# A change to a kernel

A Trainium2 kernel in raw Bass. Each change is traced through the code before it is run; then its result is given, and at the end why.

## The inputs

The reference program's inputs, by name, type and shape:

~~~text
L0_attn_x: float32 [1, 4096, 256]
L0_attn_ln_w: float32 [256]
L0_attn_ln_b: float32 [256]
L0_attn_W_in: float32 [256, 768]
L0_attn_conv_w: float32 [384, 3]
L0_attn_A: float32 [16, 16]
L0_attn_Bm: float32 [16, 384]
L0_attn_Cm: float32 [384, 16]
L0_attn_W_out: float32 [384, 256]
L0_ffn_sim_matrix: float32 [256, 16]
L0_ffn_gates: float32 [16]
L0_ffn_q_proj: float32 [16, 256, 128]
L0_ffn_k_proj: float32 [16, 256, 128]
L0_ffn_v_proj: float32 [16, 256, 128]
L0_ffn_o_proj: float32 [16, 128, 256]
L0_c: float32 [1, 256]
L0_wmod: float32 [256, 1536]
~~~

## The kernel

This version passes the check below. Parts that the changes do not touch are left out, as marked.

~~~python
from contextlib import ExitStack
import concourse.bass as bass
from concourse import mybir
F32 = mybir.dt.float32
F32R = mybir.dt.float32r
ALU = mybir.AluOpType
ACT = mybir.ActivationFunctionType
AX_X = mybir.AxisListType.X
def adaln_block_kernel(nc, x, ln_w, ln_b, w_in, conv_w, a_mat, a_mat_t, bm_t, cm_t, w_out,
                       sim, gates, q_proj, k_proj, v_proj, o_proj, cond, wmod, out):
    P = 128
    N, C = x.shape
# ... lines 13 to 15 left out
    S = a_mat.shape[0]
    TAPS = conv_w.shape[1]
    E, _, H = q_proj.shape
    BT = 512
    TT = BT // P
# ... lines 21 to 38 left out
    def upto(i, p, per, k=0):
        return i * (2 * per) + (p * per + k)
    def wait(eng, sem, value):
        if not isinstance(value, int) or value > 0:
            eng.wait_ge(sem, value)
    class Link:
# ... lines 45 to 49 left out
        def done(self, ins):
            ins.then_inc(self.sem, 1)
            self.n += 1
        def wait(self):
            self.eng.wait_ge(self.sem, self.base + self.n)
# ... lines 55 to 67 left out
    with ExitStack() as whole:
        def alloc(stack):
            def sb(name, shape, dt=F32):
                return stack.enter_context(nc.sbuf_tensor(name, shape, dt))
# ... lines 72 to 74 left out
        sb = alloc(whole)
# ... lines 76 to 82 left out
        ps = whole.enter_context(nc.psum_tensor("ps", [P, 8, 512], F32))
# ... lines 84 to 138 left out
        sb = alloc(one)
# ... lines 140 to 293 left out
        PAIRS = E // 2
# ... lines 295 to 315 left out
        with nc.Block() as block:
            @block.sync
            def _(sp):
# ... lines 319 to 390 left out
                def slot(i, p, ahead):
# ... lines 392 to 402 left out
                    if ahead == 0:
                        for g in range(NB - 1):
# ... lines 405 to 422 left out
                            for n in range(*OP_GROUPS[g // 2] if g % 2 else (0, 0)):
                                store_o(n)
                                if n + 3 < PAIRS:
# ... lines 426 to 430 left out
            def _(pool):
# ... lines 432 to 447 left out
                def inv_std(i, p, n):
                    pool.wait_ge(mv_ready, upto(i, p, 2, n + 1))
                    link_a.done(nc.gpsimd.tensor_tensor(var_eps[:, n], mv[:, n, :, 1], eps[:], ALU.add))
# ... lines 451 to 460 left out
                def second_norm(i, p):
                    link_b.block(i, p)
                    pool.wait_ge(mv2_ready, upto(i, p, 1, 1))
                    link_b.done(nc.gpsimd.tensor_tensor(var_eps[:, 2], mv[:, 2, :, 1], eps[:], ALU.add))
                    link_b.wait()
                    nc.gpsimd.tensor_tensor(rs[:, 2], var_eps[:, 2], minus_half[:], ALU.pow).then_inc(rs2_ready, 1)
                def residual(i, p):
# ... lines 468 to 473 left out
                    nc.gpsimd.tensor_tensor(x2, xt, hb, ALU.add).then_inc(r_ready, 1)
# ... lines 475 to 477 left out
                def row_norms(i, p):
# ... lines 479 to 481 left out
                    link_b.done(nc.gpsimd.tensor_scalar(sumsq[:], sumsq[:], 1e-24, None, ALU.max))
# ... lines 483 to 541 left out
            def _(act):
# ... lines 543 to 568 left out
                def data_out(i, p, first=False):
                    wait(act, conv_ready, upto(i, p, 1, 0))
                    wait(act, u_ready, upto(i, p, 1, 0))
                    if first:
                        act.wait_ge(mod_mm, 3)
                        nc.scalar.mul(data[:, :, 0:TAPS - 1], ident[:, 0:FI * (TAPS - 1)].rearrange(
# ... lines 575 to 582 left out
                def evacuate_projection(f0, f1, i, p):
                    for f in range(f0, f1):
                        act.wait_ge(proj_mm, upto(i, p, 2 * FI, f + 1))
                        src = ps[:, X0 + (f + 2) % 3, :]
                        if f < FI:
                            nc.scalar.copy(data[:, f, TAPS - 1:], src)
                            nc.scalar.mul(cv[:, f], src, cw[:, f, TAPS - 1:TAPS]).then_inc(proj_evac, 1)
# ... lines 590 to 661 left out
                data_out(0, 0, first=True)
# ... lines 663 to 717 left out
            def _(dve):
# ... lines 719 to 726 left out
                def stats(src, n, chain):
                    for t in range(TT):
                        ins = nc.vector.bn_stats(bst[:, n, t], src[:, t])
                    chain.done(ins)
# ... lines 731 to 739 left out
                def modulate(dst, src, n, first):
                    for t in range(TT):
                        ins = nc.vector.scalar_tensor_tensor(out=dst[:, t], in0=src[:, t], scalar=mv[:, n, t, 0:1],
                                                             in1=modv[:, first], op0=ALU.subtract, op1=ALU.mult)
                    return ins
                def shift(dst, n, second):
                    for t in range(TT):
                        ins = nc.vector.scalar_tensor_tensor(out=dst[:, t], in0=dst[:, t], scalar=rs[:, n, t:t + 1],
                                                             in1=modv[:, second], op0=ALU.mult, op1=ALU.add)
                    return ins
                def norm_piece(n, i, p):
# ... lines 751 to 754 left out
                    elif n == 1:
                        wait(dve, r_ready, upto(i, p, 1, 0))
                        dve.wait_ge(mv_ready, upto(i, p, 2, 1))
                        link.done(modulate(hb, xt, 0, 1))
                    elif n == 2:
                        link.wait()
                        dve.wait_ge(rs_ready, upto(i, p, 2, 1))
                        link.done(shift(hb, 0, 0))
# ... lines 763 to 769 left out
                def conv_piece(j, i, p):
# ... lines 771 to 775 left out
                    for f in range(FI):
                        ins = nc.vector.scalar_tensor_tensor(out=cv[:, f], in0=data[:, f, j:j + BT],
                                                             scalar=cw[:, f, j:j + 1], in1=cv[:, f],
                                                             op0=ALU.mult, op1=ALU.add)
                    if j < TAPS - 2:
                        taps.done(ins)
                    else:
                        ins.then_inc(conv_ready, 1)
                def carry_in(i, p):
                    dve.wait_ge(scan_in, upto(i, p, 16, 16))
                    dve.wait_ge(carry_mm, upto(i, p, 1, 0))
                    tt(scan_s[0][0:S, 0:1], scan_s[0][0:S, 0:1], ps[0:S, X2, 0:1], ALU.add
                       ).then_inc(carry_added, 1)
                def scan_step(k, i, p):
# ... lines 790 to 792 left out
                    tt(scan_s[(k + 1) % 2][:], scan_s[k % 2][:], ps[:, X0, (k % 2) * GT:(k % 2 + 1) * GT], ALU.add
# ... lines 794 to 805 left out
                def op(ins):
                    more.done(ins)
                out_ps = ps[:, X0:X0 + 2, :].rearrange("p b (t c) -> p (b t) c", c=C)
                def x2_piece(n, i, p):
                    if n == 0:
# ... lines 811 to 813 left out
                        tt(x2, x2, out_ps, ALU.add).then_inc(x2_ready, 1)
# ... lines 815 to 836 left out
                def route_piece(n, i, p):
# ... lines 838 to 864 left out
                    elif n == 4:
                        link.wait()
                        op(nc.vector.scalar_tensor_tensor(out=lg_rest[:], in0=first_hot[:], scalar=-1e30,
                                                          in1=lg[:], op0=ALU.mult, op1=ALU.add))
# ... lines 869 to 880 left out
                    elif n == 7:
                        link.wait()
                        op(tt(pick[:], pick[:], first_hot[:], ALU.add))
# ... lines 884 to 886 left out
                        op(tt(pick[:], pick[:], hard[:], ALU.add))
                    elif n == 8:
# ... lines 889 to 892 left out
                        op(tr(w_sum[:], pick[:], AX_X, ALU.add))
# ... lines 894 to 937 left out
                pre.done(tt(c_sig[:], c_sig[:], c_col[:], ALU.mult))
# ... lines 939 to 941 left out
                pre.done(ins)
                dve.wait_ge(mod_mm, 1)
                ts(modv[:, 1], ps[:, X0, C:2 * C], 1.0, None, ALU.add)
                pre.done(nc.vector.tensor_copy(modv[:, 0], ps[:, X0, 0:C]))
# ... lines 946 to 951 left out
                ts(modv[:, 4], ps[:, X2, 0:C], 1.0, None, ALU.add)
# ... lines 953 to 957 left out
                for blk in (powers[:, 0, pad:], powers_t[:, 0]):
                    ins = tt(blk, blk, ident[:], ALU.add)
# ... lines 960 to 964 left out
                pre.done(tt(sim_sq[:], simt, simt, ALU.mult))
# ... lines 966 to 969 left out
                pre.done(ins)
                pre.wait()
                for n, g in enumerate((2, 5)):
                    nc.vector.scalar_tensor_tensor(out=modv[:, g], in0=modv[:, g], scalar=-1.0,
                                                   in1=modv[:, g], op0=ALU.mult, op1=ALU.max)
                    ins = ts(g_tmp[:, n], g_tmp[:, n], -1.0, None, ALU.add)
                pre.done(ins)
# ... lines 977 to 1024 left out
                def slot(i, p, ahead):
                    c, a = following(i, p), (i + 1, p)
                    dve.wait_ge(w_ready, upto(i, p, 1, 1))
                    for s in range(STEPS):
# ... lines 1029 to 1035 left out
                        else:
                            dve.wait_ge(moe_acc, upto(i, p, STEPS, s))
                            nc.vector.scalar_tensor_tensor(out=dst, in0=src, scalar=w, in1=dst,
                                                           op0=ALU.mult, op1=ALU.add).then_inc(moe_acc, 1)
# ... lines 1040 to 1060 left out
            def _(pe):
# ... lines 1062 to 1101 left out
                def input_term(i, p, first=False):
                    pe.wait_ge(u_ready, upto(i, p, 1, 1))
                    pe.wait_ge(proj_evac, upto(i, p, 2 * FI, 2 * FI))
                    if not first:
# ... lines 1106 to 1116 left out
                def scan_piece(k, i, p, first=False):
# ... lines 1118 to 1120 left out
                    elif first:
# ... lines 1122 to 1188 left out
                pe.wait_ge(bu_ready, 1)
                n2_transposes(0, 1)
                pe.wait_ge(col_ss, 1)
                next_power(8)
                pe.wait_ge(pow_ready, SCAN)
                for k in range(SCAN):
                    scan_piece(k, 0, 0, first=True)
                for f in range(FI):
                    project(f, 0, 1, early=True)
                pe.wait_ge(parts_ready, 1)
                pe.wait_ge(wout_ready, 1)
                pe.wait_ge(proj_evac, 3 * FI)
                y_piece(0, 0, 2)
                out_piece(0, 0)
                for f in range(FI, 2 * FI):
                    project(f, 0, 1, early=True)
                input_term(0, 1, first=True)
                pe.wait_ge(bu_ready, 2)
                h2_transposes(0, 0)
                pe.wait_ge(sn_ready, 1)
                logits_piece(0, 0)
                pe.wait_ge(w_lo_ready, E)
                def slot(i, p, ahead):
                    c, a = following(i, p), (i + 1, p)
                    pe.wait_ge(xlo_ready, upto(i, p, 1, 1))
                    for s in range(STEPS):
                        t, e = divmod(s, E)
                        wait(pe, moe_acc, upto(i, p, STEPS, s - MOE_BANKS + 1))
                        rows = slice(t * P, (t + 1) * P)
                        for k in range(KC):
                            for n, (x_part, w_part) in enumerate(((xt_hi, w_hi), (xt_hi, w_lo), (xt_lo, w_hi))):
                                ins = nc.tensor.matmul(
                                    ps[:, s % MOE_BANKS, 0:H3], x_part[p][:, k, rows],
                                    w_part[:, k, e].rearrange("p t h -> p (t h)"),
                                    start=(k == 0 and n == 0), stop=(k == KC - 1 and n == 2))
                        ins.then_inc(moe_mm, 1)
                        if s == 4 and not (isinstance(i, int) and 2 * i + p == 0):
                            qk_transposes(*before(i, p), TT - 1)
                        if e == 4 and t:
                            qk_transposes(i, p, t - 1)
                        r = s - late(i, p)
                        if ahead:
                            if r == 0:
                                carry_piece(*c)
                            if r in SCAN_AT:
                                scan_piece(SCAN_AT[r], *c)
                            if r == PE_Y:
                                y_piece(*c, ahead)
                            if r == PE_OUT:
                                out_piece(*c)
                            if r == PE_TRANSPOSE_H2:
                                h2_transposes(*c)
                            if r == PE_LOGITS:
                                logits_piece(*c)
                        if ahead >= 2:
                            if r == PE_TRANSPOSE_N2:
                                n2_transposes(*a)
                            if PE_PROJECT <= r < PE_PROJECT + 2 * FI:
                                project(r - PE_PROJECT, *a)
                            if r == PE_BU:
                                input_term(*a)
                        if not ahead and s >= MAX_FROM and (s - MAX_FROM) % 2 == 0 and (s - MAX_FROM) // 2 < MAX_EARLY:
                            max_piece((s - MAX_FROM) // 2)
                    if ahead == 0:
                        qk_transposes(i, p, TT - 1)
                slots(pe, slot)
        one.close()
        three = whole.enter_context(ExitStack())
        sb = alloc(three)
        v_lo = sb("v_lo", [P, NT, H], F32R)
        o_hi = sb("o_hi", [P, E, C], F32R)
        o_lo = sb("o_lo", [P, E, C], F32R)
        PB = 3
        pf = sb("pf", [P, PB, BT])
        p_hi = sb("p_hi", [P, PB, BT], F32R)
        p_lo = sb("p_lo", [P, PB, BT], F32R)
        rest = memory_rest[:]
        p_sum = rest[:, 0:2 * BT].rearrange("p (q n) -> p q n", q=2)
        ot_hi = sb("ot_hi", [P, 2, BT], F32R)
        ot_lo = sb("ot_lo", [P, 2, BT], F32R)
        neg_max = sb("neg_max", [P, TT])
        shift_diag = sb("shift_diag", [P, BT], F32R)
# ... lines 1271 to 1278 stand in the diff
        neg_max_ready = sem("neg_max_ready")
        diag_ready = sem("diag_ready")
        shift_mm = sem("shift_mm")
        shift_ready = sem("shift_ready")
        seeded = sem("seeded")
        act_scaled = sem("act_scaled")
        act_summed = sem("act_summed")
        s_mm = sem("s_mm")
        pf_ready = sem("pf_ready")
        p_hi_ready = sem("p_hi_ready")
        p_lo_ready = sem("p_lo_ready")
        p_summed = sem("p_summed")
        pv_mm = sem("pv_mm")
        sum_mm = sem("sum_mm")
        inv_sum_ready = sem("inv_sum_ready")
        w_out_ready = sem("w_out_ready")
        ot_hi_ready = sem("ot_hi_ready")
        ot_lo_ready = sem("ot_lo_ready")
        o_mm = sem("o_mm")
        y_acc = sem("y_acc")
        yo_ready = sem("yo_ready")
        x2_in = [sem(f"x2_in{t}") for t in range(TT)]
        tail_scaled = sem("tail_scaled")
        tail_summed = sem("tail_summed")
        tail_acc = sem("tail_acc")
        out_done = [sem("out_done0"), sem("out_done1")]
        S_BANK, MAX_BANK, O_BANK, Y_BANK = 0, 2, 3, 5
        MAX_BANKS = (MAX_BANK, 7)
        SUM_BANK = Y_BANK
        MAX_AT, n = {}, 0
        for j in range(NT):
            MAX_AT[j] = [n + m for m in range(2 if j % 3 == 0 else 1) if n + m < NT] if j >= 4 else []
            n += len(MAX_AT[j])
        MAX_DONE = max(j for j in range(NT) if MAX_AT[j]) + 1
        LAG = 2
        assert TT * PAIRS == NT and TT * KG == NT
        TAIL_BANKS = (5, 6, 0, 1, 2, 7)
        act_part = p_sum[:, 0].rearrange("p (a c) -> p a c", a=2)
        class Split:
            def __init__(self, act_pairs):
                self.act_pairs = act_pairs
                self.act_per_tile = len(act_pairs)
                self.dve_first = min(n for n in range(PAIRS) if n not in act_pairs)
                self.adds = 2 * len(act_pairs) - 1
                self.act_per_block = TT * len(act_pairs)
                self.dve_per_block = 2 * (NT - self.act_per_block)
            def by_act(self, j):
                return j % PAIRS in self.act_pairs
            def n_act(self, j):
# ... lines 1328 to 1334 stand in the diff
            start()
            body(0, 0, True, False)
            body(0, 1, False, False)
            with eng.Fori(1, NB // 2 - 1) as i:
                body(i, 0, False, False)
                body(i, 1, False, False)
            body(NB // 2 - 1, 0, False, False)
            body(NB // 2 - 1, 1, False, True)
            finish()
        with nc.Block() as block:
            @block.sync
            def _(sp):
                for g in range(NB):
                    sp.wait_ge(v_out, 32 * (g + 1) * TT if g < NB - 1 else 32 * (NT - TT) + 16 * TT)
                    sp.dma_start(v_lo[:, g * TT:(g + 1) * TT, :].bitcast(F32),
                                 tok_view(v_dram[1])[:, g * TT:(g + 1) * TT, :]).then_inc(vlo_in[g], 16)
                for l, part in enumerate((o_hi, o_lo)):
                    for n in range(3):
                        sp.wait_ge(op_out[n], 32 * len(range(n, PAIRS, 3)))
                    sp.dma_start(part[:].bitcast(F32), o_dram[l]).then_inc(o_in, 16)
                ov = tok_view(out)
                x2v = tok_view(x2_dram)
                def load_x2(i, p, t):
                    sp.dma_start(x2b[:, t:t + 1], x2v[:, tiles(i, p, t), :]).then_inc(x2_in[t], 16)
                def outputs(i, p, last=False):
                    for t in range(TT):
                        sp.wait_ge(yo_ready, upto(i, p, TT, t + 1))
                        sp.dma_start(ov[:, tiles(i, p, t), :], yo[:, t % 2:t % 2 + 1, :]).then_inc(out_done[t % 2], 16)
                        if not last:
                            load_x2(*following(i, p), t)
                for t in range(TT):
                    load_x2(0, 0, t)
                outputs(0, 0)
                outputs(0, 1)
                with sp.Fori(1, NB // 2 - 1) as i:
                    outputs(i, 0)
                    outputs(i, 1)
                outputs(NB // 2 - 1, 0)
                outputs(NB // 2 - 1, 1, last=True)
                for n in range(2):
                    sp.wait_ge(out_done[n], 16 * NB * TT // 2)
            @block.gpsimd
# ... lines 1377 to 1399 stand in the diff
                        pool.wait_ge(pf_ready, upto(i, p, NT, j + 1))
                        if j == 0:
                            wait(pool, sum_mm, upto(i, p, 1, -1))
                            apart(pool)
                            nc.gpsimd.tensor_copy(p_sum[:, p], pf[:, 0]).then_inc(p_summed, 1)
                        else:
                            pool.wait_ge(p_summed, upto(i, p, NT, j))
                            nc.gpsimd.tensor_tensor(p_sum[:, p], p_sum[:, p], pf[:, j % PB], ALU.add
                                                    ).then_inc(p_summed, 1)
                        if not first:
                            if j >= LAG and MAIN.by_act(j - LAG):
                                add_halves(*before(i, p), j - LAG)
                            if j % PAIRS == LAG + 1 and j >= PAIRS:
                                finish_tile(*before(i, p), j // PAIRS - 1)
                    if not first:
                        for j in range(NT - LAG, NT):
                            if MAIN.by_act(j):
                                add_halves(*before(i, p), j)
                        finish_tile(*before(i, p), TT - 1)
                def finish():
                    done = 0
                    for j in range(NT):
                        if not TAIL.by_act(j):
                            continue
                        t, a = j // PAIRS, TAIL.n_act(j)
                        halves = [pf[:, a % PB, n * C:(n + 1) * C] for n in range(2)]
                        total = act_part[:, t % 2]
                        pool.wait_ge(tail_scaled, a + 1)
                        if j % PAIRS == TAIL.act_pairs[0]:
                            wait(pool, yo_ready, NT - TT + t - 1 if t >= 2 else 0)
                            nc.gpsimd.tensor_tensor(total, halves[0], halves[1], ALU.add).then_inc(tail_summed, 1)
                            done += 1
                        else:
                            for n in range(2):
                                pool.wait_ge(tail_summed, done)
                                nc.gpsimd.tensor_tensor(total, total, halves[n], ALU.add).then_inc(tail_summed, 1)
                                done += 1
                def start():
                    for n in range(3):
                        pool.wait_ge(op_out[n], 32 * len(range(n, PAIRS, 3)))
                cycle(pool, start, body, finish)
            @block.scalar
            def _(act):
                def load_q(i, p):
                    queries = bass.ds(i * (2 * BT) + p * BT, BT)
                    for l, q_part in enumerate((q_hi, q_lo)):
                        act.dma_start(q_part[:, p].bitcast(F32), qk_dram[l, :, 0, queries]).then_inc(q_in, 16)
                def build_diag(i, p):
                    act.wait_ge(neg_max_ready, upto(i, p, 1, 1))
                    for t in range(TT):
                        ins = nc.scalar.mul(shift_diag[:, t * P:(t + 1) * P], ident[:], neg_max[:, t:t + 1])
                    ins.then_inc(diag_ready, 1)
                def shift_out(i, p):
                    act.wait_ge(shift_mm, upto(i, p, 1, 1))
                    wait(act, seeded, upto(i, p, NT, 0))
                    nc.scalar.copy(shift_rows[:], ps[:, MAX_BANKS[0], :]).then_inc(shift_ready, 1)
                    act.wait_ge(shift_ready, upto(i, p, 1, 1))
                def seed(j):
                    nc.scalar.copy(ps[:, S_BANK + j % 2, :], shift_rows[:]).then_inc(seeded, 1)
                def scale_half(i, p, j):
                    t, pair = divmod(j, PAIRS)
                    m = MAIN.n_act(j)
                    if j == MAIN.act_pairs[0]:
                        act.wait_ge(w_out_ready, upto(i, p, 1, 1))
# ... lines 1464 to 1470 stand in the diff
                                            w_out_s[:, p, t, e:e + 1])
                    ins.then_inc(act_scaled, 1)
                def start():
                    build_diag(0, 0)
                    shift_out(0, 0)
                    seed(0)
                    seed(1)
                    act.wait_ge(qk_out, 32 * NT)
                def body(i, p, first, last):
                    for j in range(NT):
                        if not last and j == MAX_DONE + 2:
                            build_diag(*following(i, p))
                        if not last and j == NT - 1:
                            shift_out(*following(i, p))
                            act.wait_ge(p_hi_ready, upto(i, p, NT, NT - 1))
                            seed(0)
                        act.wait_ge(s_mm, upto(i, p, NT, j + 1))
                        wait(act, p_summed, upto(i, p, NT, last_user(j)))
                        wait(act, p_lo_ready, upto(i, p, NT, last_user(j)))
                        wait(act, pv_mm, upto(i, p, NT, last_user(j)))
                        buf = j % PB
                        nc.scalar.activation(pf[:, buf], ps[:, S_BANK + j % 2, :], ACT.Exp, scale=SCALE
                                             ).then_inc(pf_ready, 1)
                        nc.scalar.activation(p_hi[:, buf], ps[:, S_BANK + j % 2, :], ACT.Exp, scale=SCALE
                                             ).then_inc(p_hi_ready, 1)
                        if j == 0 and not first and not last:
                            load_q(*following(i, p))
                        if not first and j >= LAG and MAIN.by_act(j - LAG):
                            scale_half(*before(i, p), j - LAG)
                        if j < NT - 2 or j == NT - 1 and not last:
                            act.wait_ge(p_hi_ready, upto(i, p, NT, j + 1))
                            seed((j + 2) % NT)
                    if not first:
                        for j in range(NT - LAG, NT):
                            if MAIN.by_act(j):
                                scale_half(*before(i, p), j)
                    act.wait_ge(pv_mm, upto(i, p, NT, NT))
                    wait(act, o_mm, upto(i, p, NT, -NT))
                    nc.scalar.copy(ot_hi[:, p], ps[:, O_BANK + p, :]).then_inc(ot_hi_ready, 1)
                def finish():
                    act.wait_ge(w_out_ready, NB)
                    act.wait_ge(p_summed, NB * NT)
                    act.wait_ge(p_lo_ready, NB * NT)
                    for j in range(NT):
                        if not TAIL.by_act(j):
                            continue
                        t, a = j // PAIRS, TAIL.n_act(j)
                        act.wait_ge(o_mm, (NB - 1) * NT + j + 1)
                        if a >= PB:
                            tile, of = divmod(a - PB, TAIL.act_per_tile)
                            act.wait_ge(tail_summed, tile * TAIL.adds + 2 * of + 1)
                        for n in range(2):
                            e = 2 * (j % PAIRS) + n
                            ins = nc.scalar.mul(pf[:, a % PB, n * C:(n + 1) * C],
                                                ps[:, TAIL_BANKS[j % len(TAIL_BANKS)], n * C:(n + 1) * C],
                                                w_out_s[:, 1, t, e:e + 1])
                        ins.then_inc(tail_scaled, 1)
                cycle(act, start, body, finish)
            @block.vector
            def _(dve):
                def max_piece(i, p, j):
                    dve.wait_ge(max_mm, upto(i, p, NT, j + 1))
                    t, g = divmod(j, KG)
                    nc.vector.tensor_reduce(mx[:, t, g:g + 1], ps[:, MAX_BANKS[j % 2], :], AX_X, ALU.max
                                            ).then_inc(max_red, 1)
                def max_all(i, p):
                    dve.wait_ge(max_red, upto(i, p, NT, NT))
                    wait(dve, diag_ready, upto(i, p, 1, 0))
                    nc.vector.tensor_reduce(neg_max[:], mx[:], AX_X, ALU.max, negate=True).then_inc(neg_max_ready, 1)
                def start():
                    for t in range(TT):
                        dve.wait_ge(max_mm, NT - TT + t + 1)
                        nc.vector.tensor_reduce(mx[:, t, KG - 1:KG], ps[:, MAX_BANK + t, :], AX_X, ALU.max
                                                ).then_inc(max_red, 1)
                    max_all(0, 0)
                def low_part(i, p, j):
                    dve.wait_ge(p_hi_ready, upto(i, p, NT, j + 1))
                    wait(dve, pv_mm, upto(i, p, NT, last_user(j)))
                    nc.vector.tensor_tensor(p_lo[:, j % PB], pf[:, j % PB], p_hi[:, j % PB].bitcast(F32),
                                            ALU.subtract).then_inc(p_lo_ready, 1)
                def accumulate(i, p, j):
                    t, pair = divmod(j, PAIRS)
                    dve.wait_ge(o_mm, upto(i, p, NT, j + 1))
                    for n in range(2):
                        e = 2 * pair + n
                        src, w = ps[:, Y_BANK + j % 2, n * C:(n + 1) * C], w_out_s[:, p, t, e:e + 1]
                        if pair == MAIN.dve_first and n == 0:
# ... lines 1558 to 1560 left out
                        else:
                            dve.wait_ge(y_acc, upto(i, p, MAIN.dve_per_block, MAIN.n_dve(j) + n))
                            so_far = y[:, t % 2]
                        nc.vector.scalar_tensor_tensor(out=y[:, t % 2], in0=src, scalar=w, in1=so_far,
                                                       op0=ALU.mult, op1=ALU.add).then_inc(y_acc, 1)
# ... lines 1566 to 1576 left out
                def body(i, p, first, last):
                    for j in range(NT + LAG):
# ... lines 1579 to 1585 left out
                        if not first:
# ... lines 1587 to 1590 left out
                            if j >= LAG and not MAIN.by_act(j - LAG):
                                accumulate(*before(i, p), j - LAG)
                def finish():
# ... lines 1594 to 1597 left out
                    def join(t, chain):
                        dve.wait_ge(tail_summed, (t + 1) * TAIL.adds)
                        dve.wait_ge(tail_acc, chain)
                        dve.wait_ge(out_done[t % 2], 16 * ((NT - TT + t) // 2))
                        nc.vector.tensor_tensor(yo[:, t % 2], y[:, t % 2], act_part[:, t % 2], ALU.add
                                                ).then_inc(yo_ready, 1)
                    for j in range(NT):
                        if TAIL.by_act(j):
                            continue
                        t, pair = divmod(j, PAIRS)
                        dve.wait_ge(o_mm, (NB - 1) * NT + j + 1)
                        for n in range(2):
# ... lines 1610 to 1612 left out
                            if pair == TAIL.dve_first and n == 0:
# ... lines 1614 to 1619 left out
                            nc.vector.scalar_tensor_tensor(out=y[:, t % 2], in0=src, scalar=w, in1=so_far,
                                                           op0=ALU.mult, op1=ALU.add).then_inc(tail_acc, 1)
# ... lines 1622 to 1627 left out
            def _(pe):
# ... lines 1629 to 1645 left out
                def values(i, p, j):
# ... lines 1647 to 1649 left out
                    dst, buf = ps[:, O_BANK + p, :], j % PB
# ... lines 1651 to 1653 left out
                def bank_freed(i, p, j):
                    if MAIN.by_act(j - 2):
                        wait(pe, act_scaled, upto(i, p, MAIN.act_per_block, MAIN.n_act(j - 1) if j >= 2 else
                                                  MAIN.n_act(NT + j - 1) - MAIN.act_per_block))
                    else:
                        wait(pe, y_acc, upto(i, p, MAIN.dve_per_block, MAIN.n_dve(j - 1) if j >= 2 else
                                             MAIN.n_dve(NT + j - 1) - MAIN.dve_per_block))
# ... lines 1661 to 1667 left out
                def project(i, p, j, tail=False):
                    t, pair = divmod(j, PAIRS)
# ... lines 1670 to 1672 left out
                    if tail:
                        held = j - len(TAIL_BANKS) + 1
                        if held > 0:
                            wait(pe, tail_acc, TAIL.n_dve(held))
                            wait(pe, tail_scaled, TAIL.n_act(held))
# ... lines 1678 to 1682 left out
                    dst = ps[:, TAIL_BANKS[j % len(TAIL_BANKS)] if tail else Y_BANK + j % 2, :]
# ... lines 1684 to 1696 left out
                def body(i, p, first, last):
                    for j in range(NT + LAG):
                        if first and j % TT == 0 and j < NT:
# ... lines 1700 to 1704 left out
                        if first and j % TT == LAG:
# ... lines 1706 to 1711 left out
                        if not first and j == 1:
                            sums(*before(i, p))
                        if not first and j >= LAG:
# ... lines 1715 to 1719 left out
                    if first:
# ... lines 1721 to 1750 left out
~~~

## The check

Each version is built for the chip and then run in the instruction-level simulator with its race detector on. The run must end, and the outputs must be finite and agree with the reference within bounds. A version can fail by a data race, a semaphore race, a deadlock, NaN or inf, wrong values, a read of memory that it has not written, or a refusal by the build. The simulator fills memory that was never written with NaN and refuses most reads of bytes that still belong to an earlier tile.

## Change 1, to the kernel above

~~~diff
--- before.py
+++ after.py
@@ -1271,8 +1271,9 @@
         shift_rows = sb("shift_rows", [P, BT])
         act_half = sb("act_half", [P, PB, 2, C])
         w_out_s = sb("w_out_s", [P, 2, TT, E])
-        y, yo, act_total = (rest[:, 2 * BT + n * 2 * C:2 * BT + (n + 1) * 2 * C].rearrange("p (a c) -> p a c", a=2)
-                            for n in range(3))
+        act_total = sb("act_total", [P, 2, 2 * C])
+        y, yo = (rest[:, 2 * BT + n * 2 * C:2 * BT + (n + 1) * 2 * C].rearrange("p (a c) -> p a c", a=2)
+                 for n in range(2))
         x2b = sb("x2b", [P, TT, C])
         o_in = sem("o_in")
         vlo_in = [sem(f"vlo_in{g}") for g in range(NB)]
@@ -1328,7 +1329,8 @@
                 return sum(self.by_act(m) for m in range(j))
             def n_dve(self, j):
                 return 2 * (j - self.n_act(j))
-        MAIN, TAIL = Split((1, 4, 6)), Split((0, 2, 4, 6))
+        MAIN, TAIL = Split((0, 2, 4, 6)), Split((0, 2, 4, 6))
+        FOLDS = MAIN.act_per_tile
         def last_user(j):
             return j - PB + 1 if j >= PB else max(m for m in range(NT) if m % PB == j) + 1 - NT
         def cycle(eng, start, body, finish):
@@ -1377,23 +1379,28 @@
             def _(pool):
                 def add_halves(i, p, j):
                     t, m = j // PAIRS, MAIN.n_act(j)
-                    first = j % PAIRS == MAIN.act_pairs[0]
-                    done = upto(i, p, TT * MAIN.adds, t * MAIN.adds + 2 * (m - t * MAIN.act_per_tile) - (not first))
-                    halves = [act_half[:, m % PB, n] for n in range(2)]
+                    of = m - t * MAIN.act_per_tile
+                    done = upto(i, p, TT * FOLDS, t * FOLDS + of - 1)
                     total = act_total[:, t % 2]
+                    scaled = [act_half[:, n % PB].rearrange("p a c -> p (a c)") for n in (m - 1, m)]
+                    if of == 0:
+                        return
                     pool.wait_ge(act_scaled, upto(i, p, MAIN.act_per_block, m + 1))
-                    if first:
+                    if of == 1:
                         wait(pool, yo_ready, upto(i, p, TT, t - 1))
-                        nc.gpsimd.tensor_tensor(total, halves[0], halves[1], ALU.add).then_inc(act_summed, 1)
+                        nc.gpsimd.tensor_tensor(total, scaled[0], scaled[1], ALU.add).then_inc(act_summed, 1)
                     else:
-                        for n in range(2):
-                            pool.wait_ge(act_summed, done + n)
-                            nc.gpsimd.tensor_tensor(total, total, halves[n], ALU.add).then_inc(act_summed, 1)
+                        pool.wait_ge(act_summed, done)
+                        nc.gpsimd.tensor_tensor(total, total, scaled[1], ALU.add).then_inc(act_summed, 1)
+                    if of == MAIN.act_per_tile - 1:
+                        pool.wait_ge(act_summed, done + 1)
+                        nc.gpsimd.tensor_tensor(total[:, 0:C], total[:, 0:C], total[:, C:2 * C], ALU.add
+                                                ).then_inc(act_summed, 1)
                 def finish_tile(i, p, t):
                     pool.wait_ge(y_acc, upto(i, p, MAIN.dve_per_block, MAIN.n_dve((t + 1) * PAIRS)))
-                    pool.wait_ge(act_summed, upto(i, p, TT * MAIN.adds, (t + 1) * MAIN.adds))
+                    pool.wait_ge(act_summed, upto(i, p, TT * FOLDS, (t + 1) * FOLDS))
                     wait(pool, out_done[t % 2], upto(i, p, 16 * TT // 2, 16 * (t // 2)))
-                    nc.gpsimd.tensor_tensor(yo[:, t % 2], y[:, t % 2], act_total[:, t % 2], ALU.add
+                    nc.gpsimd.tensor_tensor(yo[:, t % 2], y[:, t % 2], act_total[:, t % 2, 0:C], ALU.add
                                             ).then_inc(yo_ready, 1)
                 def body(i, p, first, last):
                     for j in range(NT):
@@ -1464,7 +1471,7 @@
                     act.wait_ge(o_mm, upto(i, p, NT, j + 1))
                     held = m - PB
                     tile, of = divmod(held, MAIN.act_per_tile)
-                    wait(act, act_summed, upto(i, p, TT * MAIN.adds, tile * MAIN.adds + 2 * of + 1))
+                    wait(act, act_summed, upto(i, p, TT * FOLDS, tile * FOLDS + max(of, 1)))
                     for n in range(2):
                         e = 2 * pair + n
                         ins = nc.scalar.mul(act_half[:, m % PB, n], ps[:, Y_BANK + j % 2, n * C:(n + 1) * C],
~~~

### Trace

1. The hunks in order.
 - Allocation: `act_total` becomes its own tile `[P, 2, 2 * C]`. `y` and `yo` remain the first two views of `rest`, and `x2b` is allocated after the new tile.
 - Split: `MAIN` goes from `(1, 4, 6)` to `(0, 2, 4, 6)`, with `FOLDS = MAIN.act_per_tile`. This touches every count built from `MAIN`.
 - Pool: `add_halves` adds whole 2C-wide slots and folds once. It touches `act_half`, `act_total`, `act_scaled`, `act_summed` and `yo_ready`. `finish_tile` waits on `FOLDS` counts and reads `act_total[:, t % 2, 0:C]`.
 - Scalar: `scale_half` has a new `act_summed` wait.

2. Sizes. Act pair 6 together with `TT * PAIRS == NT` fits PAIRS = 8, TT = 4, NT = 32. `act_part = p_sum[:, 0]` split in two and used C wide gives C = 256. `act_total` is then 2*512*4 = 4096 bytes per partition. `y` at n=0 and `yo` at n=1 keep their offsets 2*BT and 2*BT+2*C, and the generator yields two items for two names. Does 4 KiB still fit? Printed phase-three tiles, with H = 128 assumed: 48 KiB for `v_lo`, `o_hi`, `o_lo`; 18 for `pf`, `p_hi`, `p_lo`; 8 for `ot_*`; 4 for the shift tiles; 6 for `act_half`; 0.5 for `w_out_s`; 4 for `x2b`; 4 new. That is about 92.5 KiB of roughly 208 usable. The outer tiles are left out, so the total cannot be formed. Growth is small.

3. New addresses. `act_total` and the shifted `x2b` lie over phase-one bytes. `act_total` is first written in body(0, 1), since `add_halves` runs only under `not first`. By then Pool's start has waited on `op_out`, and a whole block of exponentials has passed after `act.wait_ge(qk_out, 32 * NT)`. `x2b` is loaded by sync after its waits on `v_out` and `op_out`. Whether its new bytes overlap a buffer that a `qk_out` store still reads depends on left-out allocations. This stays a residual doubt.

4. Counts of the split. Per tile, pairs 0, 2, 4, 6 give m = 0..3. `act_per_tile` = 4, `act_per_block` = 16, `dve_first` = 1, and `dve_per_block` = 2*(32-16) = 32. For DVE, j=1 gives `n_dve(1)` = 2*(1-1) = 0, so n=0 takes the first branch and n=1 waits for 1. j=3 gives `n_dve` = 2*(3-2) = 2, so it waits for 2 then 3. j=9, the first of tile 1, has `n_dve` = 2*(9-5) = 8, equal to four earlier pairs at two increments. The chain closes.

5. `act_summed` arithmetic. Tile t: of=0 returns. of=1 adds once, reaching 4t+1. of=2 waits `done` = 4t+1 and reaches 4t+2. of=3 waits 4t+2, reaches 4t+3, waits `done + 1` = 4t+3, folds, and reaches 4t+4. Four increments match `FOLDS`, and `finish_tile` waits (t+1)*4. The Trainium skill's GPSIMD page says consecutive Pool instructions are not a barrier between cores; here each read of `total` has a wait on the previous write anyway.

6. Does the of=1 add read both slots validly? `scaled` holds slots (m-1)%3 and m%3. The wait is `act_scaled` at m+1. ACT increments once per pair, on the second multiply, and the skill makes ScalarE's queue strict FIFO. Count m+1 therefore covers both pairs. For m=4 (of=0) nothing is read; for m=5 the slots are 1 and 2. Slot width is 2*256 = 512, equal to `total`. All operands are SBUF, which is legal for GpSimd.

7. Could ACT overwrite a slot before its late read? Pair of=0 is now consumed only at of=1. `scale_half` for m waits for the consumer of m-3. m=3: held 0, of 0, `max(0,1)` gives 1, the add that reads slots 0 and 1. m=4: held 1, count 1. m=5: held 2, count 2. m=6: held 3, count 3, the add (the fold reads only `total`). m=7: held 4, tile 1, count 4+1 = 5. For a new block m=0: divmod(-3, 4) = (-1, 1), count -4+1 = -3, so 16-3 = 13, tile 3's first add. m=1 gives -2 and m=2 gives -1, consuming of=2 and of=3. In the very first block the values are negative integers and `wait` skips them, when no slot holds data. Closed by `tile * FOLDS + max(of, 1)`.

8. `act_total` reuse. The of=1 add of tile t overwrites buffer t%2, last read by `finish_tile` of t-2. Its wait is `yo_ready` at t-1. For t=2 that is 1, meaning tile 0 done. For t=0 it is -1 relative, so the previous block's tile 2 is done. The upper half was read by a fold that `finish_tile` itself waited for. Pool issue order: tile 0's fold at j=8, `finish_tile(0)` at j=11, tile 2's first add at j=20. No self-block.

9. Can ACT now deadlock, since pair 0 is its work? At j=2, after both exponentials, `scale_half(before, 0)` waits `w_out_ready`, because `j == MAIN.act_pairs[0]` is true at 0, and then `o_mm` at 1. Seeds 2 and 3 are already issued, and `p_hi_ready` 3 does not lie behind this wait. PE issues `sums` at j=1 and projects pair 0 from j=2. DVE computed the weights in time for its own pair 0 at j=2 in the old split, so no later exponential was needed. `p_summed` of the previous block comes from adds already issued. The ring wait at m=3 (j=8) needs Pool's add at j=4. No cycle appears, though the PE and DVE lines that form `w_out_s` are left out.

10. PSUM banks. `Y_BANK + j % 2` puts every ACT pair in bank 5 and every DVE pair in bank 6. `bank_freed` for j=2 tests `by_act(0)` and waits `n_act(1)` = 1. j=3 waits `n_dve(2)` = 2*(2-1) = 2. j=0 tests -2 % 8 = 6, an act pair, with `n_act(31)` - 16 = 0, the whole previous block. j=1 tests 7, a DVE pair: 32-32 = 0. `SUM_BANK` is also 5; its previous user, pair 6, is ACT's under both splits. The left-out lines guarding `sums` keep the same kind of predecessor.

11. DVE's first branch (lines 1558 to 1560) now runs at pair 1. Its waits are left out. `TAIL` already has `dve_first` = 1 with similar code, but a wait keyed to j == 0 there would be lost; nothing printed shows one. The tail keeps `TAIL.adds` = 7, `tail_summed` and `act_part`, none of them altered.

12. Values. Each tile sums eight ACT halves. Adding slots elementwise and then folding columns 0:C with C:2C gives the same sum in another order. The fold writes exactly its first input's range, so overlap is elementwise. `yo` reads `0:C` after count 4(t+1).

13. Weighing. The riskiest new access is ACT's rewrite of a three-slot ring whose first slot is consumed one pair late, closed by `tile * FOLDS + max(of, 1)`. Remaining doubts are the unseen space total, the moved `x2b`, and the unseen DVE first branch. No printed line leads to a failure, so the forecast is a pass.

Verdict before the run: it passes the check (chance of passing: 84 in 100).

### Result

The version failed with a data race.

~~~text
RaceCondition: Single-core race (core 0)
WRITE(act_half) without proper synchronization with prior op READ(act_half) which is Pool instruction #264, but this WRITE is only synchronized with Pool instructions through #263.
Prior Instruction I-11680 :  PL TensorTensor wait:S[act_summed]>=14 out=[dt.float32@act_total_set+512:[[1024, 128], [1, 512]]] in=[dt.float32@act_total_set+512:[[1024, 128], [1, 512]], dt.float32@act_half_set:[[1536, 128], [1, 512]]] op=AluOpType.add  update:S[act_summed]++1
Current Instruction I-14010 : ACT Activation wait:S[act_summed]>=R[Activation_tmp_14007] out=[dt.float32@act_half_set:[[1536, 128], [1, 256]]] in=[dt.float32@ps_set+2560:[[4096, 128], [1, 256]], 0, dt.float32@w_out_s_set+64:[[128, 128], [1, 1]], 0] func=ActivationFunctionType.Identity 
~~~

## Trying a fix

The prior op is Pool's add with `act_summed` >= 14: `done` for tile 3, of=3, so m=15, reading slot 15 % 3 = 0 of `act_half`. The current op is ACT's `nc.scalar.mul` into slot 0 from `ps_set+2560` (bank 5) with `w_out_s_set+64` (p=1, pair 0): m=0 of the next block. The new `MAIN` makes `act_per_block` 16, no multiple of PB; it was 12. But `held = m - PB` still gives -3, which is m=13 in slot 1, so the wait asks for the previous block's 13, while the add that reads m=15 raises 14 to 15. A repair can find the previous user of the same slot when m < PB. Changing `held` does so without another slot; every other printed ring index stays inside one block.

~~~diff
--- before.py
+++ after.py
@@ -1470,5 +1470,6 @@
                         act.wait_ge(w_out_ready, upto(i, p, 1, 1))
                     act.wait_ge(o_mm, upto(i, p, NT, j + 1))
-                    held = m - PB
+                    held = m - PB if m >= PB else max(n for n in range(-PB, 0)
+                                                      if (n + MAIN.act_per_block) % PB == m)
                     tile, of = divmod(held, MAIN.act_per_tile)
                     wait(act, act_summed, upto(i, p, TT * FOLDS, tile * FOLDS + max(of, 1)))
~~~

For m=0, 1, 2 `held` becomes -1, -3, -2, so the waits ask for the previous block's 15, 13, 14; m=0 now waits for the very add in the message. No cycle is seen: Pool issues that add at the end of its preceding body, needing only multiplies ACT has already issued. The fold to 16 waits for 15, so the count stays ordered. Risks left are unseen DVE and PE waits that may assume the old split, hidden so far by this race. Chance of passing: 87 in 100.

The patched version passed the check.

The run confirms that the changed `held` closes the reported race and that no second fault showed; the patched version was not run on a chip. It cures the fault, with waits for exactly the adds that free the three slots, and keeps the whole change. "every other printed ring index stays inside one block" is false: `pf`, `p_hi` and `p_lo` are indexed `j % PB` across blocks, guarded by `last_user(j)`.

## Why change 1 failed

Going back by the ring's length finds a slot's previous user only while the index runs on, or where its restart comes after a multiple of that length. `m = MAIN.n_act(j)` restarts in every block. In the original kernel 12 uses divide by 3, which protected the same indexing. A chip is exposed too. By the code no wait orders the pair, and the Trainium skill's architecture overview says that engines run in parallel unless a semaphore separates them. Actual corruption there is not run.

The trace in hindsight. Step 7 went wrong. It asked the right question and reached "count -4+1 = -3, so 16-3 = 13, tile 3's first add" for m=0 of a new block. It then closed without asking which slot m=0 overwrites, as if three uses back were always the same slot, across the restart of `m` as well. Step 4 had already set down `act_per_block` = 16. The printed `last_user` shows the pattern for such a ring: it searches for the last m with `m % PB == j`, because NT = 32 does not divide by 3 either. The patched version gives `held` a search of that kind.

The other edge cases of step 7 were safe before the patch: m=1 waited for 14 where slot 1 needs 13, and m=2 waited for 15 where slot 2 needs 14. Step 13 repeats the error by naming `tile * FOLDS + max(of, 1)` as the closing line. With `held = m - PB` it closes the ring only inside a block.

To carry over. When a change alters how many times per block a ring is used and its index restarts each block, check that the count divides by the number of slots. If it does not, work out for the first uses of the next block which earlier use held that slot, and compare its reader's count with the wait.
